# A change to a kernel

A Trainium2 kernel in raw Bass. Each change is traced through the code before it is run; then its result is given, and at the end why.

## The inputs

From the reference program:

~~~python
kernel_name = 'mk_hybrid_d1_jaxref_r4_7a97df'
~~~

The reference program's inputs, by name, type and shape:

~~~text
L0_attn_a_x: float32 [8, 512, 256]
L0_attn_a_c_attn_w: float32 [768, 256]
L0_attn_a_c_attn_b: float32 [768]
L0_attn_a_q2l_w: float32 [32, 16]
L0_attn_a_q2l_b: float32 [32]
L0_attn_a_kv2l_w: float32 [32, 16]
L0_attn_a_kv2l_b: float32 [32]
L0_attn_a_l2o_w: float32 [16, 32]
L0_attn_a_l2o_b: float32 [16]
L0_attn_a_wqk_w: float32 [32, 32]
L0_attn_a_wqk_b: float32 [32]
L0_attn_a_cproj_w: float32 [256, 256]
L0_attn_a_cproj_b: float32 [256]
L0_attn_b_gamma: float32 [256]
L0_attn_b_beta: float32 [256]
L0_attn_b_in_w: float32 [256, 1024]
L0_attn_b_conv_w: float32 [512, 4]
L0_attn_b_conv_b: float32 [512]
L0_attn_b_xproj_w: float32 [512, 96]
L0_attn_b_dt_w: float32 [64, 512]
L0_attn_b_dt_b: float32 [512]
L0_attn_b_A_log: float32 [512, 16]
L0_attn_b_D_skip: float32 [512]
L0_attn_b_conv_w_b: float32 [512, 4]
L0_attn_b_conv_b_b: float32 [512]
L0_attn_b_xproj_w_b: float32 [512, 96]
L0_attn_b_dt_w_b: float32 [64, 512]
L0_attn_b_dt_b_b: float32 [512]
L0_attn_b_A_log_b: float32 [512, 16]
L0_attn_b_D_skip_b: float32 [512]
L0_attn_b_merge_w: float32 [1024, 512]
L0_attn_b_out_w: float32 [512, 256]
L0_ffn_w_gate: float32 [704, 256]
L0_ffn_w_up: float32 [704, 256]
L0_ffn_w_down: float32 [256, 704]
~~~

## The kernel

This version passes the check below. Parts that the changes do not touch are left out, as marked.

~~~python
from contextlib import ExitStack
import numpy as np
import concourse.bass as bass
from concourse import mybir
from concourse.alu_op_type import AluOpType as ALU
ACT = mybir.ActivationFunctionType
AX = mybir.AxisListType
F32 = mybir.dt.float32
BF16 = mybir.dt.bfloat16
I32 = mybir.dt.int32
P = 128
B, T, C = 8, 512, 256
TT = T // P
CK = C // P
H, HD, L = 16, 16, 32
HL = H * L
MT = HL // P
F = 704
FT = (F + P - 1) // P
FR = F - (FT - 1) * P
FH = F // 2
BLK = 16
DI, DS, DC, DR = 512, 16, 4, 64
DT = DI // P
PAD = DC - 1
TP = T + 2 * PAD
XD = DR + 2 * DS
EPS = 1e-5
SCALE = float(L) ** -0.5
NEG = -1e30
MAGIC = 1.5 * 2.0 ** 22
EXPONENT = 0x7F800000
TIE = 1.0 + 2.0 ** -22
class Steps:
    def __init__(self, sem, known):
        self.sem, self.known = sem, known
        self.n = self.before = 0
        self.names = {}
    def mark(self, *name):
        self.n += 1
        if name:
            self.names[name] = self.n
        return 1
    def loop(self):
        self.before = self.n
    def at(self, b, *name):
        return b * self.known.get("per", 1) + self.known.get(name, 1)
    def now(self, b=0):
        return b * self.known.get("per", 1) + self.n
    def table(self):
        return {**self.names, "per": self.n - self.before}
def hybrid_block(nc, known, d, out):
    with ExitStack() as ctx:
        def sb(name, shape, dt=F32):
            return ctx.enter_context(nc.sbuf_tensor("sb_" + name, shape, dt))
        def sem(name):
            return ctx.enter_context(nc.semaphore(name))
# ... lines 58 to 85 left out
        xin = sb("xin", [P, TT, C])
        x = sb("x", [P, TT, C])
        xh = sb("xh", [P, TT, C])
        xT = sb("xT", [P, CK, T])
        stats = sb("stats", [P, TT, 6])
        halves = sb("halves", [P, 5, TT])
        mean = sb("mean", [P, TT])
        ve, rstd, minus_half = sb("ve", [P, TT]), sb("rstd", [P, TT]), sb("minus_half", [P, TT])
        nmax, esum = sb("nmax", [P, TT * H]), sb("esum", [P, TT * H])
        NB = F // BLK
        q_amax, q_s, q_r = sb("q_amax", [P, 4, NB]), sb("q_s", [P, 4, NB]), sb("q_r", [P, 4, NB])
        ARENA = 24800
        arena = sb("arena", [P, ARENA])
        place = [0]
        def area(*shape, start=None, rows=P):
            if start is not None:
                place[0] = start
# ... lines 103 to 115 left out
        qf = area(H, T)
        val = area(TT, H * 2 * HD)
# ... lines 118 to 124 left out
        xq = area(TT, C)
# ... lines 126 to 151 left out
        psum = ctx.enter_context(nc.psum_tensor("banks", [P, 8, T], F32))
        s_w, s_xin, s_out = sem("weights_loaded"), sem("x_loaded"), sem("out_stored")
        V = Steps(sem("vector_steps"), known.get("V", {}))
        A = Steps(sem("scalar_steps"), known.get("A", {}))
        E = Steps(sem("tensor_steps"), known.get("E", {}))
        G = Steps(sem("gpsimd_steps"), known.get("G", {}))
        def col(ap, n):
            return ap.rearrange("(a p) -> p a", p=n)
# ... lines 160 to 201 left out
        LOADED = 16 * len(loads)
        def by_block(ap):
            return ap.rearrange("p (a e) -> p a e", e=BLK)
        def weight_rows(i):
            return rows_gu[:, i * F:i * F + F] if i < 2 * CK else rows_d[:, (i - 2 * CK) * F:(i - 2 * CK) * F + F]
        def spread(scales, i, n):
            return scales[:, i, 0:n // BLK].unsqueeze(2).to_broadcast([P, n // BLK, BLK])
        x_dram = d["x"].rearrange("b (t p) c -> b p t c", p=P)
# ... lines 210 to 212 left out
        def _(sp):
            sp.sem_inc(s_out, 1)
            sp.wait_ge(V.sem, V.at(0, "cleared"))
            for dst, src in loads:
                sp.dma_start(dst, src, allow_slow_non_contiguous=True).then_inc(s_w, 16)
            sp.dma_start(xin[:, :, :], x_dram[0]).then_inc(s_xin, 16)
            with sp.Fori(0, B - 1) as b:
                sp.wait_ge(V.sem, V.at(b, "attended", TT - 1))
                sp.dma_start(xin[:, :, :], x_dram[b + 1]).then_inc(s_xin, 16)
                sp.wait_ge(V.sem, V.at(b, "ffn_out", 1, TT - 1))
                sp.dma_start(out_dram[b], x[:, :, :]).then_inc(s_out, 16)
            sp.wait_ge(V.sem, V.at(B - 1, "ffn_out", 1, TT - 1))
            sp.dma_start(out_dram[B - 1], x[:, :, :]).then_inc(s_out, 16)
            sp.wait_ge(s_out, 16 * B + 1)
        @block.vector
        def _(v):
            def chain(b=0):
                v.wait_ge(V.sem, V.now(b))
            def quantize(b, *jobs):
                def own():
                    v.wait_ge(V.sem, V.now(b) - (len(jobs) - 1))
                for src, n, i, _ in jobs:
                    own()
                    v.tensor_reduce(q_amax[:, i, 0:n // BLK], by_block(src), AX.X, ALU.max,
                                    apply_absolute_value=True).then_inc(V.sem, V.mark())
                for src, n, i, _ in jobs:
                    own()
                    v.tensor_scalar(q_s[:, i, 0:n // BLK], q_amax[:, i, 0:n // BLK], 1.0 / 6.0, 1e-12,
                                    ALU.mult, ALU.max).then_inc(V.sem, V.mark())
                for src, n, i, _ in jobs:
                    own()
                    v.tensor_scalar(q_amax[:, i, 0:n // BLK], q_s[:, i, 0:n // BLK], TIE, None,
                                    ALU.mult).then_inc(V.sem, V.mark())
                for src, n, i, _ in jobs:
                    own()
                    v.reciprocal(q_r[:, i, 0:n // BLK], q_amax[:, i, 0:n // BLK]).then_inc(V.sem, V.mark())
                for src, n, i, _ in jobs:
                    own()
                    v.tensor_tensor(by_block(qn[i]), by_block(src), spread(q_r, i, n), ALU.mult
                                    ).then_inc(V.sem, V.mark())
                for src, n, i, _ in jobs:
                    own()
                    v.tensor_scalar(qm[i].bitcast(I32), qn[i].bitcast(I32), EXPONENT, None,
                                    ALU.bitwise_and).then_inc(V.sem, V.mark())
                for src, n, i, _ in jobs:
                    own()
                    v.tensor_scalar(qm[i], qm[i], 1.0, MAGIC, ALU.max, ALU.mult).then_inc(V.sem, V.mark())
                for src, n, i, _ in jobs:
                    own()
                    v.tensor_tensor(qn[i], qn[i], qm[i], ALU.add).then_inc(V.sem, V.mark())
                for src, n, i, name in jobs:
                    own()
                    v.tensor_tensor(qn[i], qn[i], qm[i], ALU.subtract).then_inc(V.sem, V.mark("grid", *name))
            def layernorm(src, dst, b, i):
                for t in range(TT):
                    v.bn_stats(stats[:, t], src[:, t]).then_inc(V.sem, V.mark())
                chain(b)
                v.tensor_tensor(halves[:, 0], stats[:, :, 1], stats[:, :, 4], ALU.add).then_inc(V.sem, V.mark())
                v.tensor_tensor(halves[:, 1], stats[:, :, 1], stats[:, :, 4], ALU.subtract).then_inc(V.sem, V.mark())
                v.tensor_tensor(halves[:, 2], stats[:, :, 2], stats[:, :, 5], ALU.add).then_inc(V.sem, V.mark())
                chain(b)
                v.tensor_scalar(mean[:, :], halves[:, 0], 0.5, None, ALU.mult).then_inc(V.sem, V.mark())
                v.scalar_tensor_tensor(halves[:, 3], halves[:, 1], 0.25, halves[:, 1], ALU.mult, ALU.mult
                                       ).then_inc(V.sem, V.mark())
                v.tensor_scalar(halves[:, 4], halves[:, 2], 1.0 / C, EPS, ALU.mult, ALU.add).then_inc(V.sem, V.mark())
                chain(b)
                v.tensor_tensor(ve[:, :], halves[:, 3], halves[:, 4], ALU.add).then_inc(V.sem, V.mark("var", i))
                v.wait_ge(G.sem, G.at(b, "rstd", i))
                for t in range(TT):
                    v.tensor_scalar(dst[:, t], src[:, t], mean[:, t:t + 1], rstd[:, t:t + 1],
                                    ALU.subtract, ALU.mult).then_inc(V.sem, V.mark("normed", i, t))
            def ffn(b, f):
                layernorm(x, xh, b, 1 if f == 0 else 4)
                def input_rows(t):
                    return xh[:, t], C, 2 + t % 2, ("xq", f, t)
                def add(t):
                    v.wait_ge(E.sem, E.at(b, "down", f, t))
                    v.tensor_tensor(x[:, t], x[:, t], psum[:, 6, 0:C], ALU.add
                                    ).then_inc(V.sem, V.mark("ffn_out", f, t))
                quantize(b, input_rows(0), input_rows(1))
                for t in range(TT):
                    v.wait_ge(A.sem, A.at(b, "silu", f, t))
                    chain(b)
                    v.tensor_tensor(hh.rearrange("p (a b) -> p a b", b=FH),
                                    sg[:, t % 2].rearrange("p (a b) -> p a b", b=FH),
                                    psum[:, 2:4, 0:FH], ALU.mult).then_inc(V.sem, V.mark("h", f, t))
                    chain(b)
                    if t >= 2:
                        v.wait_ge(G.sem, G.at(b, "hq", f, t - 2))
                    hidden = hh, F, t % 2, ("hq", f, t)
                    if t + 2 < TT:
                        v.wait_ge(G.sem, G.at(b, "xq", f, t))
                        quantize(b, hidden, input_rows(t + 2))
                    else:
                        quantize(b, hidden)
                    if t >= 1:
                        add(t - 1)
                add(TT - 1)
            v.memset(w_qk[:, :], 0.0).then_inc(V.sem, V.mark())
            v.memset(w_proj[:, :, :], 0.0).then_inc(V.sem, V.mark())
            v.memset(minus_half[:, :], -0.5).then_inc(V.sem, V.mark("cleared"))
            v.wait_ge(s_w, LOADED)
            v.tensor_scalar(qk17[:, :, L:2 * L:2], qk17[:, :, 1:L:2], -1.0, None, ALU.mult).then_inc(V.sem, V.mark())
            v.tensor_copy(qk17[:, :, L + 1:2 * L:2], qk17[:, :, 0:L:2]).then_inc(V.sem, V.mark("qk17"))
            v.wait_ge(E.sem, E.at(0, "mt17"))
            v.tensor_copy(mt17, psum[0:17, 0, 0:HD]).then_inc(V.sem, V.mark("mt17"))
            for i in range(3 * CK):
                if i >= 2:
                    v.wait_ge(G.sem, G.at(0, "wq", i - 2))
                quantize(0, (weight_rows(i), F, i % 2, ("wq", i)))
            v.wait_ge(A.sem, A.at(0, "set_up"))
            v.wait_ge(E.sem, E.at(0, "set_up"))
            V.loop()
            with v.Fori(0, B) as b:
                v.wait_ge(s_xin, b * 16 + 16)
                chain(b)
                layernorm(xin, xh, b, 0)
                for j in range(2 * MT):
                    m, w = j // 2, j % 2
                    bank = 2 + 2 * (j % 3)
                    v.wait_ge(E.sem, E.at(b, "lat_ps", j))
                    if j >= 2:
                        v.wait_ge(G.sem, G.at(b, "lat", j - 2))
                    v.scalar_tensor_tensor(cs[:, j % 2], psum[:, bank], b_lat[:, (2 * w) * MT + m:(2 * w) * MT + m + 1],
                                           cos[:, :], ALU.add, ALU.mult).then_inc(V.sem, V.mark())
                    v.scalar_tensor_tensor(sn[:, j % 2], psum[:, bank + 1],
                                           b_lat[:, (2 * w + 1) * MT + m:(2 * w + 1) * MT + m + 1],
                                           sin[:, :], ALU.add, ALU.mult).then_inc(V.sem, V.mark("rope", j))
                def peak(i):
                    t, g = divmod(i, H // 2)
                    kl = (t + 1) * P
                    v.wait_ge(E.sem, E.at(b, "score", i))
                    v.tensor_reduce(nmax[:, t * H + 2 * g:t * H + 2 * g + 2],
                                    psum[:, 2 * (i % 2):2 * (i % 2) + 2, 0:kl], AX.X, ALU.max, negate=True
                                    ).then_inc(V.sem, V.mark("peak", i))
                def invert(t):
                    v.wait_ge(A.sem, A.at(b, "exp", (t + 1) * (H // 2) - 1))
                    v.reciprocal(einv[:, t].rearrange("p (h o) -> p h o", o=L),
                                 esum[:, t * H:t * H + H].unsqueeze(2).to_broadcast([P, H, L])
                                 ).then_inc(V.sem, V.mark("einv", t))
                NI = TT * H // 2
# ... lines 354 to 366 left out
                invert(TT - 1)
                for t in range(TT):
                    v.wait_ge(A.sem, A.at(b, "yraw", t))
                    v.wait_ge(E.sem, E.at(b, "einvT", t))
                    v.tensor_tensor(yT[:, t], yraw[:, t], psum[:, t], ALU.mult).then_inc(V.sem, V.mark("yT", t))
                v.wait_ge(s_out, b * 16 + 1)
                for t in range(TT):
                    v.wait_ge(E.sem, E.at(b, "proj", t))
                    v.tensor_tensor(x[:, t], xin[:, t], psum[:, (4 if t < 2 else 6) + t % 2, 0:C], ALU.add
                                    ).then_inc(V.sem, V.mark("attended", t))
                chain(b)
                ffn(b, 0)
                chain(b)
                layernorm(x, xh, b, 2)
                chain(b)
                v.wait_ge(G.sem, G.at(b, "residual"))
                layernorm(xh, xh, b, 3)
                v.memset(xs[:, :, 0:PAD], 0.0).then_inc(V.sem, V.mark())
                v.memset(xs[:, :, PAD + T:TP], 0.0).then_inc(V.sem, V.mark("padded"))
                chain(b)
                for s in range(2):
                    for k in range(1, DC):
                        for m in range(DT):
                            o = k if s == 0 else 2 * PAD - k
                            if k == 1:
                                v.wait_ge(A.sem, A.at(b, "tap", s, m))
                            elif m == 0:
                                chain(b)
                            v.scalar_tensor_tensor(xc[s][:, m], xs[:, m, o:o + T], w_conv[:, s, m, k:k + 1],
                                                   xc[s][:, m], ALU.mult, ALU.add
                                                   ).then_inc(V.sem, V.mark("conv", s, m) if k == DC - 1 else V.mark())
                for s in range(2):
                    lo, hi = DR, XD
                    xd, spl = xds[s], spls[s]
                    v.wait_ge(A.sem, A.at(b, "xd", s))
                    v.tensor_copy(parts[lo:hi], xd[lo:hi]).then_inc(V.sem, V.mark())
                    chain(b)
                    v.tensor_tensor(rest[lo:hi], xd[lo:hi], parts[lo:hi], ALU.subtract).then_inc(V.sem, V.mark())
                    v.tensor_copy(spl[0:2 * DS], parts[lo:hi]).then_inc(V.sem, V.mark())
                    chain(b)
                    v.tensor_copy(part2[lo:hi], rest[lo:hi]).then_inc(V.sem, V.mark())
                    chain(b)
                    v.tensor_tensor(rest2[lo:hi], rest[lo:hi], part2[lo:hi], ALU.subtract).then_inc(V.sem, V.mark())
                    v.tensor_copy(spl[2 * DS:4 * DS], part2[lo:hi]).then_inc(V.sem, V.mark())
                    chain(b)
                    v.tensor_copy(spl[4 * DS:6 * DS], rest2[lo:hi]).then_inc(V.sem, V.mark("split", s))
                    chain(b)
                for s in range(2):
                    for m in range(DT):
                        v.wait_ge(A.sem, A.at(b, "ln", s, m))
                        v.tensor_scalar(sp_w[:, m % 2], sp_e[:, s, m], 1.0, 1.0, ALU.add, ALU.subtract
                                        ).then_inc(V.sem, V.mark())
                        v.tensor_tensor(sp_l[:, s, m], sp_l[:, s, m], dt[s][:, m], ALU.add).then_inc(V.sem, V.mark())
                        v.wait_ge(V.sem, V.now(b) - 1)
                        v.tensor_tensor(sp_e[:, s, m], sp_e[:, s, m], sp_w[:, m % 2], ALU.subtract
# ... lines 422 to 426 left out
                def feed(s):
                    edge = 0 if s == 0 else T - 1
                    v.memset(dA[:, :, :, edge:edge + 1], 0.0).then_inc(V.sem, V.mark("edge", s))
                    v.tensor_tensor(u, dt[s], xc[s], ALU.mult).then_inc(V.sem, V.mark("u", s))
                feed(0)
                chain(b)
                for s in range(2):
                    for n in range(DS):
# ... lines 435 to 441 left out
                        v.tensor_tensor_scan(b2, a2, b2, 0.0, ALU.mult, ALU.add
                                             ).then_inc(V.sem, V.mark("scan", s, n))
                        chain(b)
                        if j == DS - 1:
                            feed(1)
                        v.wait_ge(E.sem, E.at(b, "wide_c", s, n))
                        v.tensor_tensor(dBu[:, j % 3], dBu[:, j % 3],
                                        psum[:, 6 + n % 2].unsqueeze(1).to_broadcast([P, DT, T]),
                                        ALU.mult).then_inc(V.sem, V.mark("hc", s, n))
                    v.wait_ge(E.sem, E.at(b, "summed", s, DS - 1))
                    for m in range(DT):
                        v.scalar_tensor_tensor(ycat[:, s * DT + m], xc[s][:, m], d_skip[:, s, m:m + 1], psum[:, m],
                                               ALU.mult, ALU.add).then_inc(V.sem, V.mark("ycat", s, m))
                for j in range(DT):
                    v.wait_ge(E.sem, E.at(b, "merged", j))
                    v.tensor_tensor(yg[:, j], zs[:, j], psum[:, 4 + j % 2], ALU.mult).then_inc(V.sem, V.mark("yg", j))
                for t in range(TT):
                    v.wait_ge(E.sem, E.at(b, "mamba", t))
                    v.tensor_tensor(x[:, t], x[:, t], psum[:, 6 + t % 2, 0:C], ALU.add
                                    ).then_inc(V.sem, V.mark("mixed_in", t))
                chain(b)
                ffn(b, 1)
        @block.gpsimd
        def _(g):
            def power(b, i):
                g.wait_ge(V.sem, V.at(b, "var", i))
                nc.gpsimd.tensor_tensor(rstd[:, :], ve[:, :], minus_half[:, :], ALU.pow).then_inc(G.sem, G.mark("rstd", i))
            def scale(b, dst, n, i, *name):
                g.wait_ge(V.sem, V.at(b, "grid", *name))
                nc.gpsimd.tensor_tensor(by_block(dst), by_block(qn[i]), spread(q_s, i, n), ALU.mult
                                        ).then_inc(G.sem, G.mark(*name))
            def ffn(b, f):
                scale(b, xq[:, 0], C, 2, "xq", f, 0)
                scale(b, xq[:, 1], C, 3, "xq", f, 1)
                for t in range(TT):
                    if t >= 2:
                        g.wait_ge(E.sem, E.at(b, "hqT", f, t - 2))
                    scale(b, hq[:, t % 2], F, t % 2, "hq", f, t)
                    if t + 2 < TT:
                        scale(b, xq[:, t + 2], C, 2 + t % 2, "xq", f, t + 2)
            for i in range(3 * CK):
                scale(0, weight_rows(i), F, i % 2, "wq", i)
            G.loop()
            with g.Fori(0, B) as b:
                power(b, 0)
                nc.gpsimd.memset(qf, 0.0).then_inc(G.sem, G.mark("qf_zero"))
                nc.gpsimd.memset(val.rearrange("p t (h o) -> p t h o", o=2 * HD)[:, :, :, HD:2 * HD], 0.0
                                 ).then_inc(G.sem, G.mark("val_zero"))
                for j in range(2 * MT):
                    m, w = j // 2, j % 2
                    g.wait_ge(V.sem, V.at(b, "rope", j))
                    nc.gpsimd.tensor_tensor(lat[w][:, m], cs[:, j % 2], sn[:, j % 2], ALU.add
                                            ).then_inc(G.sem, G.mark("lat", j))
                power(b, 1)
                ffn(b, 0)
                power(b, 2)
                g.wait_ge(V.sem, V.at(b, "normed", 2, TT - 1))
                nc.gpsimd.tensor_tensor(x[:, :, :], x[:, :, :], xh[:, :, :], ALU.add).then_inc(G.sem, G.mark("residual"))
                power(b, 3)
                for s in range(2):
                    g.wait_ge(V.sem, V.at(b, "u", s))
                    for n in range(DS):
                        g.wait_ge(A.sem, A.at(b, "bs", s, n))
                        j = s * DS + n
                        if j >= 3:
                            g.wait_ge(E.sem, E.at(b, "summed", *divmod(j - 3, DS)))
                        nc.gpsimd.tensor_tensor(dBu[:, j % 3], u, bs[:, n % 2].unsqueeze(1).to_broadcast([P, DT, T]),
                                                ALU.mult).then_inc(G.sem, G.mark("dBu", s, n))
                power(b, 4)
                ffn(b, 1)
        @block.scalar
        def _(a):
            def copy(dst, src, *name):
                nc.scalar.activation(dst, src, ACT.Copy).then_inc(A.sem, A.mark(*name))
            def ffn(b, f):
                def turned_x(t):
                    a.wait_ge(E.sem, E.at(b, "xqT_ps", f, t))
                    copy(xT[:, :, t * P:t * P + P], psum[:, 7, 0:C].rearrange("p (a b) -> p a b", b=P), "xqT", f, t)
                turned_x(0)
                turned_x(1)
                for t in range(TT + 1):
                    if t < TT:
                        a.wait_ge(E.sem, E.at(b, "gu", f, t))
                        if t >= 2:
                            a.wait_ge(V.sem, V.at(b, "h", f, t - 2))
                        nc.scalar.activation(sg[:, t % 2].rearrange("p (a b) -> p a b", b=FH), psum[:, 0:2, 0:FH],
                                             ACT.Silu).then_inc(A.sem, A.mark("silu", f, t))
                    if t >= 1:
                        q = t - 1
                        a.wait_ge(E.sem, E.at(b, "hqT", f, q))
                        if q >= 2:
                            a.wait_ge(E.sem, E.at(b, "down", f, q - 2))
                        copy(hqT[:, q % 2, 0:4], psum[:, 4].rearrange("p (a b) -> p a b", b=P))
                        copy(hqT[:, q % 2, 4], psum[:, 5, 0:P])
                        copy(hqT[0:FR, q % 2, 5], psum[0:FR, 5, P:2 * P], "hqT_sb", f, q)
                        if q + 2 < TT:
                            turned_x(q + 2)
# ... lines 539 to 560 left out
            for c in range(FT):
                M = P if c < FT - 1 else FR
                copy(w_down[0:M, c], psum[0:M, c // 2, (c % 2) * C:(c % 2) * C + C], "set_up")
            A.loop()
            with a.Fori(0, B) as b:
                for k in range(CK):
                    a.wait_ge(E.sem, E.at(b, "xT_ps", k))
                    copy(xT[:, k], psum[:, k], "xT", k)
                a.wait_ge(G.sem, G.at(b, "qf_zero"))
                for m in range(MT):
                    a.wait_ge(E.sem, E.at(b, "qf_ps", m))
                    for r in range(4):
                        o = L * r
                        nc.scalar.activation(qf[o:o + L, 4 * m + r], psum[o:o + L, m % 2], ACT.Identity,
                                             bias=b_qk[o:o + L, 0:1], scale=SCALE).then_inc(A.sem, A.mark("qf", m))
                for t in range(TT):
                    a.wait_ge(E.sem, E.at(b, "val_ps", t))
                    if t == 0:
                        a.wait_ge(G.sem, G.at(b, "val_zero"))
                    copy(val[:, t].rearrange("p (h o) -> p h o", o=2 * HD)[:, :, 0:HD],
                         psum[:, 2 + t, 0:C].rearrange("p (h o) -> p h o", o=HD), "val", t)
                def take(t):
                    a.wait_ge(E.sem, E.at(b, "mixed", t, H // 4 - 1))
                    copy(yraw[:, t], psum[:, 6 + t % 2], "yraw", t)
# ... lines 585 to 640 left out
                for s in range(2):
                    for n in range(DS):
# ... lines 643 to 651 left out
                        for m in range(DT):
                            nc.scalar.activation(dA[:, n % 2, m, o:o + T - 1], dt[s][:, m, o:o + T - 1], ACT.Exp,
                                                 scale=neg_a[:, s, m, n:n + 1]).then_inc(A.sem, A.mark("dA", s, n))
                ffn(b, 1)
        @block.tensor
        def _(pe):
            def accumulate(dst, pairs, *name):
                for i, (lhs, rhs) in enumerate(pairs):
                    mm = pe.matmul(dst, lhs, rhs, start=(i == 0), stop=(i == len(pairs) - 1))
                if name:
                    mm.then_inc(E.sem, E.mark(*name))
            def turn(dst, src, *name):
                mm = pe.transpose(dst, src, ident[0:src.shape[0], 0:src.shape[0]])
                if name:
                    mm.then_inc(E.sem, E.mark(*name))
            def ffn(b, f):
                def turn_x(t):
                    pe.wait_ge(G.sem, G.at(b, "xq", f, t))
                    if t >= 1:
                        pe.wait_ge(A.sem, A.at(b, "xqT", f, t - 1))
                    for k in range(CK):
                        turn(psum[:, 7, k * P:k * P + P], xq[:, t, k * P:k * P + P],
                             *(("xqT_ps", f, t) if k == CK - 1 else ()))
                def gate_up(t):
                    pe.wait_ge(A.sem, A.at(b, "xqT", f, t))
                    if t >= 1:
                        pe.wait_ge(V.sem, V.at(b, "h", f, t - 1))
                    for c in range(4):
                        accumulate(psum[:, c, 0:FH],
                                   [(xT[:, k, t * P:t * P + P], w_gu[:, k, c * FH:c * FH + FH]) for k in range(CK)],
                                   *(("gu", f, t) if c == 3 else ()))
                turn_x(0)
                turn_x(1)
                gate_up(0)
                for t in range(TT):
                    if t + 1 < TT:
                        gate_up(t + 1)
                    pe.wait_ge(G.sem, G.at(b, "hq", f, t))
                    if t >= 1:
                        pe.wait_ge(A.sem, A.at(b, "hqT_sb", f, t - 1))
                    for c in range(FT):
                        M = P if c < FT - 1 else FR
                        turn(psum[0:M, 4 + c // 4, (c % 4) * P:(c % 4) * P + P], hq[:, t % 2, c * P:c * P + M],
                             *(("hqT", f, t) if c == FT - 1 else ()))
                    if t + 2 < TT:
                        turn_x(t + 2)
                    pe.wait_ge(A.sem, A.at(b, "hqT_sb", f, t))
                    if t >= 1:
                        pe.wait_ge(V.sem, V.at(b, "ffn_out", f, t - 1))
                    rows = [P] * (FT - 1) + [FR]
                    accumulate(psum[:, 6, 0:C],
                               [(hqT[0:M, t % 2, c], w_down[0:M, c]) for c, M in enumerate(rows)], "down", f, t)
# ... lines 704 to 731 left out
            for i in range(2 * F // P):
                for k in range(CK):
                    last = i == 2 * F // P - 1 and k == CK - 1
                    turn(psum[:, 3 * k + i // 4, (i % 4) * P:(i % 4) * P + P],
                         rows_gu[:, i * C + k * P:i * C + k * P + P], *(("w_gu",) if last else ()))
            pe.wait_ge(G.sem, G.at(0, "wq", 3 * CK - 1))
            pe.wait_ge(A.sem, A.at(0, "w_gu", CK - 1, 2))
            for c in range(FT):
                M = P if c < FT - 1 else FR
                for i in range(CK):
                    last = c == FT - 1 and i == CK - 1
                    turn(psum[0:M, c // 2, (c % 2) * C + i * P:(c % 2) * C + i * P + P],
                         rows_d[:, i * F + c * P:i * F + c * P + M], *(("w_down",) if last else ()))
            pe.wait_ge(A.sem, A.at(0, "set_up"))
            accumulate(psum[0:17, 7, 0:1], [(e16[:, :], ones[:, 0:1])], "set_up")
            E.loop()
            with pe.Fori(0, B) as b:
                pe.wait_ge(V.sem, V.at(b, "normed", 0, TT - 1))
                for k in range(CK):
                    for t in range(TT):
                        turn(psum[:, k, t * P:t * P + P], xh[:, t, k * P:k * P + P],
                             *(("xT_ps", k) if t == TT - 1 else ()))
                pe.wait_ge(A.sem, A.at(b, "xT", CK - 1))
                for m in range(MT + 1):
                    if m < MT:
                        for w in range(2):
                            j = 2 * m + w
# ... lines 759 to 765 left out
                    if m >= 1:
                        q = m - 1
                        pe.wait_ge(G.sem, G.at(b, "lat", 2 * q))
                        if q >= 2:
                            pe.wait_ge(A.sem, A.at(b, "qf", q - 2))
                        accumulate(psum[:, q % 2], [(w_qk[:, :], lat[0][:, q])], "qf_ps", q)
                pe.wait_ge(V.sem, V.at(b, "rope", 2 * MT - 1))
                for t in range(TT):
                    accumulate(psum[:, 2 + t, 0:C],
                               [(ones[:, :], b_v[:, :])] +
                               [(xT[:, k, t * P:t * P + P], w_v[:, k]) for k in range(CK)], "val_ps", t)
                def score(i):
                    t, g2 = divmod(i, H // 2)
                    kl = (t + 1) * P
                    if i == 0:
                        pe.wait_ge(A.sem, A.at(b, "val", TT - 1))
                        pe.wait_ge(G.sem, G.at(b, "lat", 2 * MT - 1))
                    if i >= 2:
                        pe.wait_ge(A.sem, A.at(b, "exp", i - 2))
# ... lines 785 to 804 left out
                NI = TT * H // 2
                score(0)
                score(1)
                for i in range(NI):
# ... lines 809 to 812 left out
                    for e in range(2):
                        for k in range(t + 1):
                            turn(psum[:, 4 + e, k * P:k * P + P], pr[:, i % 2, e, k * P:k * P + P],
                                 *(("turned", i) if e == 1 and k == t else ()))
                    if i + 2 < NI:
                        score(i + 2)
# ... lines 819 to 821 left out
                for t in range(TT):
                    pe.wait_ge(V.sem, V.at(b, "einv", t))
                    for g4 in range(H // 4):
                        turn(psum[:, t, g4 * P:g4 * P + P], einv[:, t, g4 * P:g4 * P + P],
                             *(("einvT", t) if g4 == H // 4 - 1 else ()))
                for t in range(TT):
                    pe.wait_ge(V.sem, V.at(b, "yT", t))
                    accumulate(psum[:, (4 if t < 2 else 6) + t % 2, 0:C],
                               [(ones[:, :], b_proj[:, :])] +
                               [(yT[:, t, g4 * P:g4 * P + P], w_proj[:, g4]) for g4 in range(H // 4)], "proj", t)
                ffn(b, 0)
                pe.wait_ge(V.sem, V.at(b, "normed", 3, TT - 1))
                for k in range(CK):
                    for t in range(TT):
                        turn(psum[:, k, t * P:t * P + P], xh[:, t, k * P:k * P + P],
                             *(("hT_ps", k) if t == TT - 1 else ()))
                pe.wait_ge(A.sem, A.at(b, "hT", CK - 1))
                for m in range(DT):
                    accumulate(psum[:, 2 + m], [(w_in[:, k, m * P:m * P + P], xT[:, k]) for k in range(CK)], "xs_ps", m)
                for j in range(DT):
                    accumulate(psum[:, (6 + j) % 8],
                               [(w_in[:, k, DI + j * P:DI + j * P + P], xT[:, k]) for k in range(CK)], "z_ps", j)
                for s in range(2):
                    pe.wait_ge(A.sem, A.at(b, "xc", s, DT - 1))
                    accumulate(psum[0:XD, 2 + s], [(w_x[:, s, k], xc[s][:, k]) for k in range(DT)], "xd_ps", s)
                for s in range(2):
                    pe.wait_ge(A.sem, A.at(b, "xd", s))
# ... lines 849 to 854 left out
                def widen_b(j):
                    s, n = divmod(j, DS)
                    if j >= 2:
                        pe.wait_ge(A.sem, A.at(b, "bs", *divmod(j - 2, DS)))
                    pe.matmul(psum[:, 4 + j % 2], sel[:, n], spls[s], start=True, stop=True
                              ).then_inc(E.sem, E.mark("wide_b", s, n))
# ... lines 861 to 880 left out
                for j in range(DT):
                    if j >= 2:
                        pe.wait_ge(V.sem, V.at(b, "yg", j - 2))
                    accumulate(psum[:, 4 + j % 2],
                               [(w_merge[:, k, j * P:j * P + P], ycat[:, k]) for k in range(2 * DT)], "merged", j)
                pe.wait_ge(V.sem, V.at(b, "yg", DT - 1))
                for t in range(TT):
                    if t >= 2:
                        pe.wait_ge(V.sem, V.at(b, "mixed_in", t - 2))
                    accumulate(psum[:, 6 + t % 2, 0:C],
                               [(yg[:, k, t * P:t * P + P], w_out[:, k]) for k in range(DT)], "mamba", t)
                ffn(b, 1)
        return {"V": V.table(), "A": A.table(), "E": E.table(), "G": G.table()}
def constants():
    bf16 = mybir.dt.np(BF16)
    rates = 1.0 / 10000.0 ** (np.arange(0, L, 2, dtype=np.float32) / np.float32(L))
    angle = np.outer(np.arange(T, dtype=np.float32), rates.astype(np.float32)).astype(np.float32)
    tile4 = lambda a: np.ascontiguousarray(np.tile(np.repeat(a, 2, axis=-1).T, (P // L, 1)).astype(np.float32))
    sel = np.zeros((3, 2 * DS, 2 * DS, P), np.float32)
    for r in range(2 * DS):
        sel[:, r, r, :] = 1.0
    e16 = np.zeros((1, 17), np.float32)
    e16[0, 16] = 1.0
    return {
        "c_ident": np.eye(P, dtype=np.float32),
        "c_identb": np.eye(P, dtype=np.float32).astype(bf16),
        "c_mask": (np.triu(np.ones((P, P), np.float32), 1) * np.float32(NEG)).astype(bf16),
        "c_sel": sel.reshape(96, 2 * DS, P).astype(bf16),
        "c_cos": tile4(np.cos(angle)), "c_sin": tile4(np.sin(angle)),
        "c_ones": np.ones((1, P), np.float32), "c_e16": e16,
    }
def kernel(**inputs):
# ... lines 913 to 920 left out
    known = {}
    for _ in range(2):
        nc = bacc.Bacc("TRN2", target_bir_lowering=False, num_devices=1)
        d = {n: nc.dram_tensor("in_" + n, a.shape, mybir.dt.from_np(a.dtype), kind="ExternalInput").ap()
             for n, a in data.items()}
        out = nc.dram_tensor("out_x", (B, T, C), F32, kind="ExternalOutput").ap()
        known = hybrid_block(nc, known, d, out)
# ... lines 928 to 930 left out
~~~

## The check

Each version is built for the chip and then run in the instruction-level simulator with its race detector on. The run must end, and the outputs must be finite and agree with the reference within bounds. A version can fail by a data race, a semaphore race, a deadlock, NaN or inf, wrong values, a read of memory that it has not written, or a refusal by the build. The simulator fills memory that was never written with NaN and refuses most reads of bytes that still belong to an earlier tile.

## Change 1, to the kernel above

~~~diff
--- before.py
+++ after.py
@@ -45,10 +45,12 @@
         self.before = self.n
     def at(self, b, *name):
         return b * self.known.get("per", 1) + self.known.get(name, 1)
+    def start(self, b):
+        return b * self.known.get("per", 1) + self.known.get("before", 1)
     def now(self, b=0):
         return b * self.known.get("per", 1) + self.n
     def table(self):
-        return {**self.names, "per": self.n - self.before}
+        return {**self.names, "per": self.n - self.before, "before": self.before}
 def hybrid_block(nc, known, d, out):
     with ExitStack() as ctx:
         def sb(name, shape, dt=F32):
@@ -221,6 +223,8 @@
                 sp.dma_start(xin[:, :, :], x_dram[b + 1]).then_inc(s_xin, 16)
                 sp.wait_ge(V.sem, V.at(b, "ffn_out", 1, TT - 1))
                 sp.dma_start(out_dram[b], x[:, :, :]).then_inc(s_out, 16)
+            sp.wait_ge(V.sem, V.at(B - 1, "attended", TT - 1))
+            sp.dma_start(xin[:, :, :], x_dram[B - 1]).then_inc(s_xin, 16)
             sp.wait_ge(V.sem, V.at(B - 1, "ffn_out", 1, TT - 1))
             sp.dma_start(out_dram[B - 1], x[:, :, :]).then_inc(s_out, 16)
             sp.wait_ge(s_out, 16 * B + 1)
@@ -263,33 +267,46 @@
                 for src, n, i, name in jobs:
                     own()
                     v.tensor_tensor(qn[i], qn[i], qm[i], ALU.subtract).then_inc(V.sem, V.mark("grid", *name))
-            def layernorm(src, dst, b, i):
-                for t in range(TT):
+            def layernorm(src, dst, b, i, part):
+                lo, hi = 2 * part, 2 * part + 2
+                chain(b)
+                for t in range(lo, hi):
                     v.bn_stats(stats[:, t], src[:, t]).then_inc(V.sem, V.mark())
                 chain(b)
-                v.tensor_tensor(halves[:, 0], stats[:, :, 1], stats[:, :, 4], ALU.add).then_inc(V.sem, V.mark())
-                v.tensor_tensor(halves[:, 1], stats[:, :, 1], stats[:, :, 4], ALU.subtract).then_inc(V.sem, V.mark())
-                v.tensor_tensor(halves[:, 2], stats[:, :, 2], stats[:, :, 5], ALU.add).then_inc(V.sem, V.mark())
+                v.tensor_tensor(halves[:, 0, lo:hi], stats[:, lo:hi, 1], stats[:, lo:hi, 4], ALU.add
+                                ).then_inc(V.sem, V.mark())
+                v.tensor_tensor(halves[:, 1, lo:hi], stats[:, lo:hi, 1], stats[:, lo:hi, 4], ALU.subtract
+                                ).then_inc(V.sem, V.mark())
+                v.tensor_tensor(halves[:, 2, lo:hi], stats[:, lo:hi, 2], stats[:, lo:hi, 5], ALU.add
+                                ).then_inc(V.sem, V.mark())
                 chain(b)
-                v.tensor_scalar(mean[:, :], halves[:, 0], 0.5, None, ALU.mult).then_inc(V.sem, V.mark())
-                v.scalar_tensor_tensor(halves[:, 3], halves[:, 1], 0.25, halves[:, 1], ALU.mult, ALU.mult
-                                       ).then_inc(V.sem, V.mark())
-                v.tensor_scalar(halves[:, 4], halves[:, 2], 1.0 / C, EPS, ALU.mult, ALU.add).then_inc(V.sem, V.mark())
+                v.tensor_scalar(mean[:, lo:hi], halves[:, 0, lo:hi], 0.5, None, ALU.mult).then_inc(V.sem, V.mark())
+                v.scalar_tensor_tensor(halves[:, 3, lo:hi], halves[:, 1, lo:hi], 0.25, halves[:, 1, lo:hi],
+                                       ALU.mult, ALU.mult).then_inc(V.sem, V.mark())
+                v.tensor_scalar(halves[:, 4, lo:hi], halves[:, 2, lo:hi], 1.0 / C, EPS, ALU.mult, ALU.add
+                                ).then_inc(V.sem, V.mark())
                 chain(b)
-                v.tensor_tensor(ve[:, :], halves[:, 3], halves[:, 4], ALU.add).then_inc(V.sem, V.mark("var", i))
-                v.wait_ge(G.sem, G.at(b, "rstd", i))
-                for t in range(TT):
+                v.tensor_tensor(ve[:, lo:hi], halves[:, 3, lo:hi], halves[:, 4, lo:hi], ALU.add
+                                ).then_inc(V.sem, V.mark("var", i, part))
+                v.wait_ge(G.sem, G.at(b, "rstd", i, part))
+                for t in range(lo, hi):
                     v.tensor_scalar(dst[:, t], src[:, t], mean[:, t:t + 1], rstd[:, t:t + 1],
                                     ALU.subtract, ALU.mult).then_inc(V.sem, V.mark("normed", i, t))
-            def ffn(b, f):
-                layernorm(x, xh, b, 1 if f == 0 else 4)
+            def ffn(b, f, arrive, meanwhile, after):
+                i = 1 if f == 0 else 4
                 def input_rows(t):
                     return xh[:, t], C, 2 + t % 2, ("xq", f, t)
                 def add(t):
                     v.wait_ge(E.sem, E.at(b, "down", f, t))
                     v.tensor_tensor(x[:, t], x[:, t], psum[:, 6, 0:C], ALU.add
                                     ).then_inc(V.sem, V.mark("ffn_out", f, t))
+                arrive(0)
+                arrive(1)
+                layernorm(x, xh, b, i, 0)
                 quantize(b, input_rows(0), input_rows(1))
+                arrive(2)
+                arrive(3)
+                layernorm(x, xh, b, i, 1)
                 for t in range(TT):
                     v.wait_ge(A.sem, A.at(b, "silu", f, t))
                     chain(b)
@@ -305,9 +322,12 @@
                         quantize(b, hidden, input_rows(t + 2))
                     else:
                         quantize(b, hidden)
+                    if t == TT - 1:
+                        meanwhile()
                     if t >= 1:
                         add(t - 1)
                 add(TT - 1)
+                after()
             v.memset(w_qk[:, :], 0.0).then_inc(V.sem, V.mark())
             v.memset(w_proj[:, :, :], 0.0).then_inc(V.sem, V.mark())
             v.memset(minus_half[:, :], -0.5).then_inc(V.sem, V.mark("cleared"))
@@ -320,13 +340,13 @@
                 if i >= 2:
                     v.wait_ge(G.sem, G.at(0, "wq", i - 2))
                 quantize(0, (weight_rows(i), F, i % 2, ("wq", i)))
+            v.wait_ge(s_xin, 16)
+            for part in range(2):
+                layernorm(xin, xh, 0, "first", part)
             v.wait_ge(A.sem, A.at(0, "set_up"))
             v.wait_ge(E.sem, E.at(0, "set_up"))
             V.loop()
             with v.Fori(0, B) as b:
-                v.wait_ge(s_xin, b * 16 + 16)
-                chain(b)
-                layernorm(xin, xh, b, 0)
                 for j in range(2 * MT):
                     m, w = j // 2, j % 2
                     bank = 2 + 2 * (j % 3)
@@ -370,17 +390,15 @@
                     v.wait_ge(E.sem, E.at(b, "einvT", t))
                     v.tensor_tensor(yT[:, t], yraw[:, t], psum[:, t], ALU.mult).then_inc(V.sem, V.mark("yT", t))
                 v.wait_ge(s_out, b * 16 + 1)
-                for t in range(TT):
+                def attended(t):
                     v.wait_ge(E.sem, E.at(b, "proj", t))
-                    v.tensor_tensor(x[:, t], xin[:, t], psum[:, (4 if t < 2 else 6) + t % 2, 0:C], ALU.add
+                    v.tensor_tensor(x[:, t], xin[:, t], psum[:, 4 + t, 0:C], ALU.add
                                     ).then_inc(V.sem, V.mark("attended", t))
+                def state_norms(part):
+                    layernorm(x, xh, b, 2, part)
+                    layernorm(xh, xq, b, 3, part)
+                ffn(b, 0, attended, lambda: state_norms(0), lambda: state_norms(1))
                 chain(b)
-                ffn(b, 0)
-                chain(b)
-                layernorm(x, xh, b, 2)
-                chain(b)
-                v.wait_ge(G.sem, G.at(b, "residual"))
-                layernorm(xh, xh, b, 3)
                 v.memset(xs[:, :, 0:PAD], 0.0).then_inc(V.sem, V.mark())
                 v.memset(xs[:, :, PAD + T:TP], 0.0).then_inc(V.sem, V.mark("padded"))
                 chain(b)
@@ -455,24 +473,33 @@
                 for j in range(DT):
                     v.wait_ge(E.sem, E.at(b, "merged", j))
                     v.tensor_tensor(yg[:, j], zs[:, j], psum[:, 4 + j % 2], ALU.mult).then_inc(V.sem, V.mark("yg", j))
-                for t in range(TT):
+                def mixed_in(t):
+                    v.wait_ge(G.sem, G.at(b, "residual"))
                     v.wait_ge(E.sem, E.at(b, "mamba", t))
-                    v.tensor_tensor(x[:, t], x[:, t], psum[:, 6 + t % 2, 0:C], ALU.add
+                    v.tensor_tensor(x[:, t], x[:, t], psum[:, 4 + t, 0:C], ALU.add
                                     ).then_inc(V.sem, V.mark("mixed_in", t))
-                chain(b)
-                ffn(b, 1)
+                def next_norm():
+                    v.wait_ge(s_xin, b * 16 + 32)
+                    for part in range(2):
+                        layernorm(xin, xh, b, 0, part)
+                ffn(b, 1, mixed_in, next_norm, lambda: None)
         @block.gpsimd
         def _(g):
-            def power(b, i):
-                g.wait_ge(V.sem, V.at(b, "var", i))
-                nc.gpsimd.tensor_tensor(rstd[:, :], ve[:, :], minus_half[:, :], ALU.pow).then_inc(G.sem, G.mark("rstd", i))
+            def power(b, i, part):
+                w = slice(2 * part, 2 * part + 2)
+                g.wait_ge(V.sem, V.at(b, "var", i, part))
+                nc.gpsimd.tensor_tensor(rstd[:, w], ve[:, w], minus_half[:, w], ALU.pow
+                                        ).then_inc(G.sem, G.mark("rstd", i, part))
             def scale(b, dst, n, i, *name):
                 g.wait_ge(V.sem, V.at(b, "grid", *name))
                 nc.gpsimd.tensor_tensor(by_block(dst), by_block(qn[i]), spread(q_s, i, n), ALU.mult
                                         ).then_inc(G.sem, G.mark(*name))
             def ffn(b, f):
+                i = 1 if f == 0 else 4
+                power(b, i, 0)
                 scale(b, xq[:, 0], C, 2, "xq", f, 0)
                 scale(b, xq[:, 1], C, 3, "xq", f, 1)
+                power(b, i, 1)
                 for t in range(TT):
                     if t >= 2:
                         g.wait_ge(E.sem, E.at(b, "hqT", f, t - 2))
@@ -481,23 +508,24 @@
                         scale(b, xq[:, t + 2], C, 2 + t % 2, "xq", f, t + 2)
             for i in range(3 * CK):
                 scale(0, weight_rows(i), F, i % 2, "wq", i)
+            power(0, "first", 0)
+            power(0, "first", 1)
             G.loop()
             with g.Fori(0, B) as b:
-                power(b, 0)
-                nc.gpsimd.memset(qf, 0.0).then_inc(G.sem, G.mark("qf_zero"))
-                nc.gpsimd.memset(val.rearrange("p t (h o) -> p t h o", o=2 * HD)[:, :, :, HD:2 * HD], 0.0
-                                 ).then_inc(G.sem, G.mark("val_zero"))
+                qh, beside = H // (2 * MT), val.rearrange("p t (h o) -> p t h o", o=2 * HD)[:, :, :, HD:2 * HD]
                 for j in range(2 * MT):
                     m, w = j // 2, j % 2
                     g.wait_ge(V.sem, V.at(b, "rope", j))
                     nc.gpsimd.tensor_tensor(lat[w][:, m], cs[:, j % 2], sn[:, j % 2], ALU.add
                                             ).then_inc(G.sem, G.mark("lat", j))
-                power(b, 1)
+                    nc.gpsimd.memset(qf[:, j * qh:j * qh + qh], 0.0).then_inc(G.sem, G.mark("qf_zero", j))
+                nc.gpsimd.memset(beside, 0.0).then_inc(G.sem, G.mark("val_zero"))
                 ffn(b, 0)
-                power(b, 2)
+                for part in range(2):
+                    power(b, 2, part)
+                    power(b, 3, part)
                 g.wait_ge(V.sem, V.at(b, "normed", 2, TT - 1))
                 nc.gpsimd.tensor_tensor(x[:, :, :], x[:, :, :], xh[:, :, :], ALU.add).then_inc(G.sem, G.mark("residual"))
-                power(b, 3)
                 for s in range(2):
                     g.wait_ge(V.sem, V.at(b, "u", s))
                     for n in range(DS):
@@ -507,8 +535,9 @@
                             g.wait_ge(E.sem, E.at(b, "summed", *divmod(j - 3, DS)))
                         nc.gpsimd.tensor_tensor(dBu[:, j % 3], u, bs[:, n % 2].unsqueeze(1).to_broadcast([P, DT, T]),
                                                 ALU.mult).then_inc(G.sem, G.mark("dBu", s, n))
-                power(b, 4)
                 ffn(b, 1)
+                for part in range(2):
+                    power(b, 0, part)
         @block.scalar
         def _(a):
             def copy(dst, src, *name):
@@ -566,8 +595,8 @@
                 for k in range(CK):
                     a.wait_ge(E.sem, E.at(b, "xT_ps", k))
                     copy(xT[:, k], psum[:, k], "xT", k)
-                a.wait_ge(G.sem, G.at(b, "qf_zero"))
                 for m in range(MT):
+                    a.wait_ge(G.sem, G.at(b, "qf_zero", 2 * m + 1))
                     a.wait_ge(E.sem, E.at(b, "qf_ps", m))
                     for r in range(4):
                         o = L * r
@@ -664,9 +693,11 @@
                 mm = pe.transpose(dst, src, ident[0:src.shape[0], 0:src.shape[0]])
                 if name:
                     mm.then_inc(E.sem, E.mark(*name))
-            def ffn(b, f):
+            def ffn(b, f, arrived):
                 def turn_x(t):
                     pe.wait_ge(G.sem, G.at(b, "xq", f, t))
+                    if t == 0:
+                        pe.wait_ge(V.sem, V.at(b, arrived, TT - 1))
                     if t >= 1:
                         pe.wait_ge(A.sem, A.at(b, "xqT", f, t - 1))
                     for k in range(CK):
@@ -746,7 +777,7 @@
             accumulate(psum[0:17, 7, 0:1], [(e16[:, :], ones[:, 0:1])], "set_up")
             E.loop()
             with pe.Fori(0, B) as b:
-                pe.wait_ge(V.sem, V.at(b, "normed", 0, TT - 1))
+                pe.wait_ge(V.sem, V.start(b))
                 for k in range(CK):
                     for t in range(TT):
                         turn(psum[:, k, t * P:t * P + P], xh[:, t, k * P:k * P + P],
@@ -826,14 +857,14 @@
                              *(("einvT", t) if g4 == H // 4 - 1 else ()))
                 for t in range(TT):
                     pe.wait_ge(V.sem, V.at(b, "yT", t))
-                    accumulate(psum[:, (4 if t < 2 else 6) + t % 2, 0:C],
+                    accumulate(psum[:, 4 + t, 0:C],
                                [(ones[:, :], b_proj[:, :])] +
                                [(yT[:, t, g4 * P:g4 * P + P], w_proj[:, g4]) for g4 in range(H // 4)], "proj", t)
-                ffn(b, 0)
+                ffn(b, 0, "attended")
                 pe.wait_ge(V.sem, V.at(b, "normed", 3, TT - 1))
                 for k in range(CK):
                     for t in range(TT):
-                        turn(psum[:, k, t * P:t * P + P], xh[:, t, k * P:k * P + P],
+                        turn(psum[:, k, t * P:t * P + P], xq[:, t, k * P:k * P + P],
                              *(("hT_ps", k) if t == TT - 1 else ()))
                 pe.wait_ge(A.sem, A.at(b, "hT", CK - 1))
                 for m in range(DT):
@@ -885,11 +916,9 @@
                                [(w_merge[:, k, j * P:j * P + P], ycat[:, k]) for k in range(2 * DT)], "merged", j)
                 pe.wait_ge(V.sem, V.at(b, "yg", DT - 1))
                 for t in range(TT):
-                    if t >= 2:
-                        pe.wait_ge(V.sem, V.at(b, "mixed_in", t - 2))
-                    accumulate(psum[:, 6 + t % 2, 0:C],
+                    accumulate(psum[:, 4 + t, 0:C],
                                [(yg[:, k, t * P:t * P + P], w_out[:, k]) for k in range(DT)], "mamba", t)
-                ffn(b, 1)
+                ffn(b, 1, "mixed_in")
         return {"V": V.table(), "A": A.table(), "E": E.table(), "G": G.table()}
 def constants():
     bf16 = mybir.dt.np(BF16)
~~~

### Trace

1. The hunks in order.
   - `Steps` gains `start(b)` and a `"before"` entry.
   - SP gains one more `xin` load, raising `s_xin`.
   - `layernorm` works on two-column halves of `stats`, `halves`, `mean`, `ve` and `rstd`. It gains a leading `chain(b)`, and its `var` and `rstd` names carry `part`.
   - Vector `ffn` takes `arrive`, `meanwhile` and `after`.
   - Norm 0 moves: once before the loop as `"first"`, then at the end of each trip.
   - `attended` and `mixed_in` become closures, both on banks 4+t.
   - Norm 3 writes `xq` rather than `xh`.
   - GpSimd `power` is split and reordered, and the `qf` memset is split by j.
   - Scalar waits on `qf_zero` per m.
   - PE waits on `V.start(b)` and on `arrived`, reads `xq` for `hT_ps`, and loses the `mixed_in` wait.

2. Semaphore arithmetic. `start(b)` is `b*per + before`, and `before` is V's count at `V.loop()`. For b=0 it covers the `"first"` norms. For b=1 it covers all of trip 0, including `next_norm` and `add(3)`. The two-pass build supplies `known`, and counts do not depend on it. So `xh` is complete before PE turns it.

3. `s_xin`. The first load gives 16, seven loop loads give 128, and the added one gives 144. `next_norm` waits for `b*16 + 32`: 32 at b=0, 80 at b=3, 144 at b=7. Each load waits for `attended` of its trip, which follows V's wait on the previous load, so two loads are never in flight together. At b=7 the norm runs on a reloaded x[7], finite and unused. The `xin` reads of norm 0 precede `attended` 3 on V, so the overwrite is ordered.

4. Could `power` order deadlock against V? In the FFN, V does part 0, quantizes rows 0 and 1, then part 1. GpSimd does `power(i,0)`, `xq` 0, `xq` 1, `power(i,1)`. V does norm 2 and norm 3 of part 0 inside FFN 0, at t=3, then both of part 1 after `add(3)`, and GpSimd, after its own FFN 0, does (2,0), (3,0), (2,1), (3,1). V's part 0 waits inside t=3, while GpSimd must first do `hq` 3. That needs `grid` of hq 3, issued before `meanwhile()`, and `hqT` 1, already behind PE. PE's `down` 3 waits for `ffn_out` 2, which V reaches after `meanwhile`, and nothing in `meanwhile` needs `down` 2 or 3. For f=1 it also needs `s_xin`, whose load waits only for `attended`. No cycle.

5. Is x complete for norm 2? At t=3, before `add(2)`, the adds done are 0 (at t=1) and 1 (at t=2). Part 0 reads x[:,0:2]. Part 1 runs after `add(3)`. Both start with `chain(b)`.

6. Statistics reuse. Norm 3 part 0 overwrites `mean[:,0:2]` and `stats` right after norm 2 part 0 read them. `chain(b)` first waits for all V work. `ve` is rewritten only after V waited for the matching `rstd`, so GpSimd has read it. `rstd` is rewritten after `var`, which counts past the earlier `normed`. Setup's `var` wait also covers `minus_half`.

7. `quantize` after the half norm: `own()` waits for `now - 1`. The last two marks are normed 0 and normed 1. Job 0 reads xh[:,0], covered. One mark later job 1 waits one higher, which covers normed 1. Rows 2 and 3 come after further chains.

8. Residual. GpSimd waits for `normed` 2, 3 and adds `xh` to `x`. Norm 3 no longer touches `xh`, so the removed V wait on `residual` has lost its purpose there. The next V touch of x or xh is `mixed_in`, which waits for `residual`. `next_norm` overwrites `xh` at t=3 of FFN 1: input row 3 was quantized at t=1, and the PE turns of `xh` belong to this trip's start.

9. `xq` as norm 3's output. Rows 0 and 1 were read by `turn_x` 0 and 1, ahead of `down` 1, which V waited for. Rows 2 and 3 follow `down` 3. GpSimd's writes reach V through `silu`, `gu`, `xqT`. PE waits for `normed` 3, 3 before reading all four rows. The next `xq` writer is FFN 1, far later. One thing is new: V's `memset(xs[:, :, 0:PAD])` is not ordered after PE's turns of `xq`. Whether `xs` and `xq` share arena bytes is in left-out lines; it stays undecided. Scalar's later xs data depends on `xs_ps`, which follows the turns.

10. Early FFN writes. V writes qn[2], qm[2], and GpSimd writes xq[:,0:2], after only `attended` 1, while PE may still read yT for proj 2 and 3. `einv` was read by the turns before, and `yraw` by V itself. Overlap with yT would race, but the placements are left out, so no finding follows.

11. PSUM. Proj banks: the old expression gives 4, 5, 6, 7, the same as 4+t. PE's `turn_x(0)` writes bank 7, and the new wait for `arrived` 3 puts that after V's reads of 4 to 7. `gate_up` uses banks 0 to 3, whose yT reads ended before proj. Mamba t=0..3 uses 4, 5, 6, 7, each once, so the removed `mixed_in` t-2 wait guarded a reuse that is gone. Banks 4 and 5 were read by `yg`, covered by `yg` 3. Banks 6 and 7 were read by `hc`, earlier on V. V's read of bank 4 beside PE's write of bank 5 touches different banks, which the Trainium skill's PSUM page allows. For `hT_ps` and `z_ps`, `normed` 3, 3 follows `ffn_out` 3, so banks 0, 1 and 6 are free.

12. Does `arrived` block? V reaches `attended` 3 or `mixed_in` 3 after quantizing rows 0 and 1, needing only GpSimd and the proj or mamba matmuls already issued. It does not.

13. `qf`. `qh` is 16/8 = 2. Memset j covers heads 2j and 2j+1. Scalar at m writes heads 4m to 4m+3 and waits for `qf_zero` 2m+1, which covers through 4m+3: m=0 gives j=1, m=3 gives j=7. PE waits only for `lat` 7, before `qf_zero` 7, so could `score` read unzeroed bytes? At i=0 it waits for `val` 3 on Scalar, after Scalar waited for `qf_zero` 7 and `val_zero`. Closed. Rope 0 implies `lat_ps` 0, behind all of the previous PE trip, so FFN leftovers under `qf` are dead. GpSimd's `lat` 2q needs no `qf` from Scalar beyond q-2, so there is no cycle.

14. Output DMA: V still waits for `s_out` at `b*16 + 1` before `attended` writes x. The trip's start has lost its chain, but rope 0 waits for PE, which waited for `V.start(b)`, so V's own earlier writes are complete.

15. New operands are SBUF slices of two fp32 columns on V and GpSimd, and no GpSimd operand is in PSUM. No buffer grows.

16. Weighing. No printed line leads to a fault. The riskiest new access is PE's turn of `xq` after norm 3, closed by `pe.wait_ge(V.sem, V.at(b, "normed", 3, TT - 1))`. The residual doubt is arena overlap of `xq` with `xs` padding, or of yT with the early FFN buffers, which would be a data race. The forecast is a pass.

Verdict before the run: it passes the check (chance of passing: 72 in 100).

### Result

The version passed the check.

## Why change 1 passed

A near version failed with a data race:

~~~text
PsumBankConflict: PSUM bank conflict (core 0): PE WRITE(banks) and the earlier DVE READ(banks) both use PSUM bank 7, partitions 0-31, and nothing orders them: the earlier instruction is DVE instruction #203 and engine PE is only synchronized with DVE instructions through #200.
Prior Instruction I-845 : DVE TensorTensor wait:S[tensor_steps]>=R[DVE_tmp_842] out=[dt.float32@sb_x_set+768:[[1024, 128], [1, 256]]] in=[dt.float32@sb_xin_set+768:[[1024, 128], [1, 256]], dt.float32@banks_set+3584:[[4096, 128], [1, 256]]] op=AluOpType.add  update:S[vector_steps]++1
[cut]
~~~

From that version to this one (the hunks that bear on the fault; one other is left out):

~~~diff
--- before.py
+++ after.py
@@ -477,5 +477,5 @@
                     v.wait_ge(G.sem, G.at(b, "residual"))
                     v.wait_ge(E.sem, E.at(b, "mamba", t))
-                    v.tensor_tensor(x[:, t], x[:, t], psum[:, 6 + t % 2, 0:C], ALU.add
+                    v.tensor_tensor(x[:, t], x[:, t], psum[:, 4 + t, 0:C], ALU.add
                                     ).then_inc(V.sem, V.mark("mixed_in", t))
                 def next_norm():
@@ -694,7 +694,9 @@
                 if name:
                     mm.then_inc(E.sem, E.mark(*name))
-            def ffn(b, f):
+            def ffn(b, f, arrived):
                 def turn_x(t):
                     pe.wait_ge(G.sem, G.at(b, "xq", f, t))
+                    if t == 0:
+                        pe.wait_ge(V.sem, V.at(b, arrived, TT - 1))
                     if t >= 1:
                         pe.wait_ge(A.sem, A.at(b, "xqT", f, t - 1))
@@ -856,8 +858,8 @@
                 for t in range(TT):
                     pe.wait_ge(V.sem, V.at(b, "yT", t))
-                    accumulate(psum[:, (4 if t < 2 else 6) + t % 2, 0:C],
+                    accumulate(psum[:, 4 + t, 0:C],
                                [(ones[:, :], b_proj[:, :])] +
                                [(yT[:, t, g4 * P:g4 * P + P], w_proj[:, g4]) for g4 in range(H // 4)], "proj", t)
-                ffn(b, 0)
+                ffn(b, 0, "attended")
                 pe.wait_ge(V.sem, V.at(b, "normed", 3, TT - 1))
                 for k in range(CK):
@@ -915,9 +917,7 @@
                 pe.wait_ge(V.sem, V.at(b, "yg", DT - 1))
                 for t in range(TT):
-                    if t >= 2:
-                        pe.wait_ge(V.sem, V.at(b, "mixed_in", t - 2))
-                    accumulate(psum[:, 6 + t % 2, 0:C],
+                    accumulate(psum[:, 4 + t, 0:C],
                                [(yg[:, k, t * P:t * P + P], w_out[:, k]) for k in range(DT)], "mamba", t)
-                ffn(b, 1)
+                ffn(b, 1, "mixed_in")
         return {"V": V.table(), "A": A.table(), "E": E.table(), "G": G.table()}
 def constants():
~~~

The weak place is PSUM bank 7 at the start of each FFN. Vector now normalizes and quantizes rows 0 and 1 before `arrive(3)`, so GpSimd can finish `xq` 0 while `attended` 3 has yet to read bank 7. PE's `turn_x(0)` writes that bank. The `xq` wait alone no longer implies the read is over.

The near version has exactly that gap. Its message names the prior instruction: an add with `sb_x_set+768` and `banks_set+3584`. 3584 is 7·512, bank 7, and the add also reads `sb_xin_set+768`, so this is `attended` 3. PE was ordered only through DVE #200, and the read is #203. The PE writer is cut from the message; it is likely `turn_x(0)`.

The passing version adds `pe.wait_ge(V.sem, V.at(b, arrived, TT - 1))` before that turn. The proj banks did not move: `(4 if t < 2 else 6) + t % 2` is already 4, 5, 6, 7, so in FFN 0 only the wait differs.

For mamba, `4 + t` uses four banks once each, so dropping the `mixed_in` t-2 wait is safe; `mixed_in` 3 still reads bank 7, and the same new wait covers it. The rule comes from the message, and the Trainium skill's PSUM page has it too: two engines on one bank and quadrant must be ordered. No chip run is shown.

The trace in hindsight. The forecast was right. Step 11 decided it, with step 12 showing that the wait cannot block.

Step 15 is false: "New operands are SBUF slices of two fp32 columns". The `qf` memset covers two heads of 512, norm 3 writes 256-wide rows of `xq`, and `mixed_in` reads `psum[:, 4 + t, 0:C]`. All are legal.

Step 4 is false in "waits only for `attended`": on SP, from trip 1 on, the load also stands behind the previous trip's `ffn_out` 1, 3 wait. That wait closes no cycle.

Step 8 is false in "Norm 3 no longer touches `xh`": `layernorm(xh, xq, b, 3, part)` still reads `xh` and only stopped writing it. Its part 1 reads `xh` after `normed` 2, 3, so `mixed_in` is not the next Vector touch either. GpSimd's residual add also only reads `xh`, so the removed wait is still not needed.

Steps 9 and 10 left the arena overlaps open, resting on left-out lines. The pass settles them for the checker: no race there. Step 16 named another riskiest access, the turn of `xq` after norm 3, not bank 7.

To carry over. When a consumer's input is made ready before the last read of a PSUM bank that the consumer will overwrite, check that what its engine waits for implies that this read is over, and not only that its input is ready.
